# A change to a kernel

A Trainium2 kernel in raw Bass. Each change is traced through the code before it is run; then its result is given, and at the end why.

## The inputs

The reference program's inputs, by name, type and shape:

~~~text
L0_attn_x: float32 [4, 1024, 128]
L0_attn_wq: float32 [128, 128]
L0_attn_wk: float32 [128, 128]
L0_attn_wv: float32 [128, 128]
L0_attn_wo_w: float32 [128, 128]
L0_attn_wo_b: float32 [128]
L0_ffn_gate_w: float32 [128, 8]
L0_ffn_gate_b: float32 [8]
L0_ffn_w1: float32 [8, 128, 512]
L0_ffn_b1: float32 [8, 512]
L0_ffn_w2: float32 [8, 512, 128]
L0_ffn_b2: float32 [8, 128]
L1_attn_Wq: float32 [128, 128]
L1_attn_Wk: float32 [128, 128]
L1_attn_Wv: float32 [128, 128]
L1_attn_Wo: float32 [128, 128]
L1_ffn_w_gate: float32 [352, 128]
L1_ffn_w_up: float32 [352, 128]
L1_ffn_w_down: float32 [128, 352]
~~~

## The kernel

This version passes the check below. Parts that the changes do not touch are left out, as marked.

~~~python
import math
import struct
from contextlib import ExitStack
import concourse.bass as bass
from concourse import mybir
P = 128
HALF = 512
TH = HALF // P
DK = 8
G = 4
NG = 4
T = 8
NH = 2
E, FC = 8, 4
BLK = 16
NB = 4
PHASES = [(0, 0), (0, 1), (1, 0), (0, 2), (1, 1), (0, 3), (1, 2), (1, 3)]
PHASE_OF = {lb: p for p, lb in enumerate(PHASES)}
STEPS = [[(g, qh, kt) for g in range(NG) for qh in range(NH) for kt in range(T)],
         [(g, qh, kt) for g in range(NG) for qh in range(NH) for kt in range(TH * (qh + 1))]]
QUADS = [[(g, qt, kh) for g in range(NG) for qt in range(T)
          for kh in range(NH if layer == 0 else 1 + qt // TH)] for layer in range(2)]
NT = 2 * T + E - 1
RING = 7
AHEAD = 12
LEAD = 26
W_STEPS, X_STEPS = 12, 4
POOL_STEPS = 8
class Plan:
    def __init__(self):
        self.slots = []
        self.start = []
        self.place = {}
        at = LEAD + AHEAD
        for layer, b in PHASES:
# ... lines 36 to 38 left out
        for p, (layer, b) in enumerate(PHASES):
            i = self.start[p]
            for s in STEPS[layer]:
                self.slot(i)["step"] = (p,) + s
                self.slot(i + 1)["pv"] = (p,) + s
                g, qh, kt = s
                if kt == self.kts(p, qh) - 1:
                    self.slot(i + 1)["out"] = (p, g, qh)
                    self.force(i + 2, ("fin", p, g, qh))
                i += 1
            i = self.start[p] - AHEAD
            for q in QUADS[layer]:
                self.slot(i)["quad"] = (p,) + q
                g, qt, kh = q
                if qt % TH == TH - 1 and kh == (NH - 1 if layer == 0 else qt // TH):
                    self.slot(i)["combine"] = (p, g, qt // TH)
                    self.force(i + 1, ("mtr", p, g, qt // TH))
                    self.slot(i + 2)["sp"].append(("rows", p, g, qt // TH))
                i += 1
        self.prepare(0, 0)
        self.weights(12)
        for p, (layer, b) in enumerate(PHASES):
            if layer == 0:
                self.finish(p)
                if p:
                    self.tiles(p)
            else:
                self.finish(p)
            if p + 1 < len(PHASES):
                if PHASES[p + 1][0] == 0:
                    self.prepare(p + 1, self.start[p] + 2 if p else self.gated[p] + T + 2,
                                 self.projected[p - 1] + 1 if p else 0)
                    if p == 0:
                        self.tiles(p)
                else:
                    lead = max(self.start[p], self.done[PHASE_OF[0, PHASES[p + 1][1]]]) + 1
                    self.prepare(p + 1, lead)
        self.number()
    def kts(self, p, qh):
        return T if PHASES[p][0] == 0 else TH * (qh + 1)
    def slot(self, i):
        while len(self.slots) <= i:
            self.slots.append(dict(step=None, pv=None, out=None, quad=None, combine=None, xs=[], act=[],
                                   late=[], pool=[], sp=[], small=[[] for _ in range(4)]))
        return self.slots[i]
    def force(self, i, event):
        self.slot(i)["xs"].append(event)
        return i
    def put(self, i, event, most=2):
        while len(self.slot(i)["xs"]) >= most:
            i += 1
        return self.force(i, event)
    def chain(self, key, i, steps, every=1):
        place = max(self.place.get(key, 0), 4 * i)
        at = []
        for e in steps:
            self.slot(place // 4)["small"][place % 4].append(e)
            at.append(place // 4)
            place += every
        self.place[key] = place
        return at
    done = {}
    projected = {}
    def finish(self, p):
        layer, b = PHASES[p]
        i = self.start[p] + len(STEPS[layer]) + 2
        if layer == 0:
            for h in range(NH):
                self.put(i - 12 + 2 * h, ("cT", p, h))
        for h in range(NH):
            i = self.put(i, ("of", p, h))
        for h in range(NH):
            i = self.put(i + 1, ("fp", p, h))
        self.projected[p] = i
        self.done[p] = max(self.done.get(p, 0), i + 1)
        if layer == 1:
            self.done[p] = max(self.done[p], self.ffn_done[p] + 1)
            self.slot(self.done[p])["sp"].append(("put", b))
        return i
    ffn_done = {}
    moved = 0
    def tiles(self, p):
        layer, b = PHASES[p]
        i = self.gated[p]
        for c in range(2 * T):
            self.slot(i + 1 + c // 2)["pool"].append(("scatter", p, c))
        first = max(i + 3 + T, self.moved + 1)
        for n in range(2):
            self.slot(max(i + 1 + T, self.moved + 1))["sp"].append(("wt", p, n))
            self.slot(max(i + 2 + T, self.moved + 1))["sp"].append(("xs", p, n))
        to = {0: self.start[1] + 6, 1: self.start[3] - 4, 2: self.start[5] - 4, 3: self.start[6] - 8}[b]
        i = first
        for n in range(NT):
            i = max(i, first + n * (to - first) // NT)
            i = self.put(i, ("gx", p, n))
            if n + 2 < NT:
                self.slot(i + 1)["sp"].append(("xs", p, n + 2))
            j = self.put(i + 1, ("unit", p, n))
            j = self.put(j + 1, ("y", p, n))
            self.slot(j + 1)["sp"].append(("ys", p, n))
            if n + 2 < NT:
                self.slot(j + 1)["sp"].append(("wt", p, n + 2))
        self.moved = j + 1
        i = j + 2
        for k in range(2):
            for t in range(T):
                i = max(i, j + 2)
                self.slot(i + t // 3)["pool"].append(("gather", p, k, t))
            i = self.chain("comb", i + T // 3 + 2, [("comb", p, k, h) for h in range(NH)], 2)[-1] + 1
        self.done[p] = max(self.done.get(p, 0), i + 1)
    gated = {}
    def weights(self, i):
        at = self.chain("w", i, [("wq", k) for k in range(W_STEPS)])[-1]
        at = max(at, self.start[0] - 6)
        for m in range(3):
            at = self.put(at + 1, ("wT", m))
    def prepare(self, p, at, flip=0):
        layer, b = PHASES[p]
        if layer == 0 and b:
            self.slot(max(0, at - 3))["sp"].append(("x", b))
        i = self.chain("ln", at, [("stats", p, t) for t in range(0, T, 2)]
                       + [("means", p, t) for t in range(0, T, TH)] + [("var", p)])[-1]
        self.slot(i)["pool"].append(("rstd", p))
        i = self.chain("ln", i + 1, [("norm", p, t) for t in range(0, T, 2)])[-1]
        i = max(i, flip - 1)
        for h in range(NH):
            i = self.put(i + 1, ("xT", p, h), 3)
        first = i
        for q in range(2):
            for h in range(NH):
                if layer == 0:
                    i = self.put(i + 1, ("pj", p, q, h, "a"), 3)
                    i = self.put(i, ("pj", p, q, h, "b"), 3)
                    if p:
                        self.slot(i)["pool"].append(("sum", p, q, h))
                        self.slot(i + 1)["pool"].append(("rem", p, q, h))
                    else:
                        self.slot(i + 1)["small"][3].append(("rem", p, q, h))
                    self.slot(i + 1)["act"].append(("hi", p, q, h))
                    self.slot(i + 1)["late"].append(("mid", p, q, h))
                else:
                    i = self.put(i + 1, ("pj", p, q, h, ""), 3)
                    self.slot(i + 1)["act"].append(("mid", p, q, h))
                self.slot(i + 2)["pool"].append(("lo", p, q, h))
            self.slot(i + 3)["sp"].append(("store", p, q))
        for g in range(NG):
            for q in range(2):
                self.slot(i + 6 + g)["sp"].append(("load", p, q, g))
        if layer == 0:
            j = self.put(i + 1 if p else self.start[0] + 2, ("lg", p))
        for h in range(NH):
            i = self.put(i + 1, ("v", p, h))
        if layer == 0:
            j = self.chain("gate", j + 1, [("best", p, t) for t in range(0, T, 2)]
                           + [("which", p, t) for t in range(0, T, 2)] + [("diff", p)])[-1]
            self.slot(j)["late"].append(("gates", p))
            j = self.chain("gate", j + 1, [(k, p) for k in ("soft0", "soft1", "soft2", "hits", "scan", "weigh", "cw")])[-1]
            j = self.put(j + 1, ("rt", p))
            j = self.chain("gate", j + 1, [(k, p) for k in ("need", "round", "ends", "starts", "place", "own",
                                                            "posf", "pos", "past", "upto", "whose")])[-1]
            self.gated[p] = max(i, j)
        else:
            for h in range(NH):
                j = self.chain("fp4", first + 1, [("xq", p, h, k) for k in range(X_STEPS)])[-1]
                i = max(i, self.rounding(j + 1, ("xq", p, h)))
                i = self.put(i + 1, ("xqT", p, h))
            for t in range(T):
                i = self.put(i + 1, ("gu", p, t, 0))
                i = self.put(i, ("gu", p, t, 1))
                j = self.chain("fp4", i + 1, [("hq", p, t, k) for k in range(X_STEPS)])[-1]
                k = self.rounding(j + 1, ("hq", p, t))
                k = self.put(k + 1, ("turn", p, t))
                self.ffn_done[p] = self.put(k + 1, ("down", p, t))
                i = max(i, j + 1)
    def rounding(self, i, what):
        i = max(i, self.place.get("pool", 0))
        self.slot(i)["late"].append(("abs",) + what)
        for k in range(0, POOL_STEPS, 2):
            i += 1
            self.slot(i)["pool"].append(("round",) + what + (k,))
        self.place["pool"] = i
        self.place["fp4"] = 4 * (i + 1)
        return i
    def number(self):
        self.steps, self.quads, self.outs, self.mtrs, self.combines, self.masks = {}, {}, {}, {}, {}, {}
        self.xs, self.by, self.fins, self.ring = {}, {}, {}, []
        self.parts, self.parts0, self.pools = {}, {}, {}
        self.at = {"E": {}, "M": {}, "X": {}}
        taken = {"A": 0, "D": 0}
        mid = 0
        for s in self.slots:
            if s["step"] is not None:
                self.steps[s["step"]] = len(self.steps)
                p, g, qh, kt = s["step"]
                if PHASES[p][0] == 1 and kt // TH == qh:
                    self.masks[s["step"]] = len(self.masks)
            if s["quad"] is not None:
                self.quads[s["quad"]] = len(self.quads)
            if s["out"] is not None:
                self.outs[s["out"]] = len(self.outs)
            if s["combine"] is not None:
                self.combines[s["combine"]] = len(self.combines)
            for pair in range(2):
                for kind, key, n in (("E", s["step"], self.steps), ("M", s["quad"], self.quads)):
                    if key is not None:
                        for j in (2 * pair, 2 * pair + 1):
                            k = 4 * n[key] + j
                            self.at[kind][k] = len(self.ring)
                            self.ring.append((kind, k))
            for e in s["xs"]:
                who = "D" if e[0] in ("pj", "lg", "rt", "mtr", "fin", "gu", "down", "fp") else "A"
                k = len(self.xs)
                self.xs[e] = k
                self.by[e] = (who, taken[who])
                taken[who] += 1
                self.at["X"][k] = len(self.ring)
                self.ring.append(("X", e))
                if e[0] == "fin":
                    self.fins[e[1:]] = len(self.fins)
                if e[0] == "mtr":
                    self.mtrs[e[1:]] = len(self.mtrs)
                if e[0] == "pj" and e[4] != "a":
                    self.parts[e[1:4]] = len(self.parts)
                    if e[4] == "b":
                        self.parts0[e[1:4]] = len(self.parts0)
            for e in s["pool"]:
                if e[0] == "round" and e[-1] == POOL_STEPS - 2:
                    self.pools[e[1:-1]] = len(self.pools)
    def bank(self, kind, k):
        return self.at[kind][k] % RING
PLAN = Plan()
def two_layer_block(nc, x, wqa0, wqb0, wka0, wkb0, wv0, wo0, gate_w, gate_b, w1, b1, w2, b2wo,
                    wq1, wk1, wv1, wo1, wg, wu, wd, rope_c, rope_s, ident_d, diag_d, expert_d, out,
                    scratch):
    f32, bf16, u32 = mybir.dt.float32, mybir.dt.bfloat16, mybir.dt.uint32
    ALU, ACT, X = mybir.AluOpType, mybir.ActivationFunctionType, mybir.AxisListType.X
    plan = PLAN
    B, S, D = x.shape
    H = NG * G
    F = w1.shape[2]
    F1 = wg.shape[0]
    FH = F1 // 2
    FC1 = -(-F1 // P)
    FL = F1 - (FC1 - 1) * P
    SCALE = 1.0 / math.sqrt(DK)
    EPS = 1e-5
    VW = 10
    VC = DK + 1
    OW = 32
    MROW = 6 * DK
    ROWS = MROW + 2
    NEG = -1e30
    ONES = struct.unpack("f", struct.pack("I", 0x3F803F80))[0]
    NX = 3
    SPLIT, SHIFT = 2.0 ** 22 + 1.0, 1.5 * 2.0 ** 22
    WHOLE = 1.5 * 2.0 ** 23
    ctx = ExitStack()
    with ctx:
        def sb(name, shape, dt=f32):
            return ctx.enter_context(nc.sbuf_tensor(name, shape, dt))
        def ps(name, width):
            return ctx.enter_context(nc.psum_tensor(name, [P, width], f32))
        def sem(name):
            return ctx.enter_context(nc.semaphore(name))
        names = ["wqa0", "wqb0", "wka0", "wkb0", "wv0", "wo0", "wq1", "wk1", "wv1", "wo1"]
        W = {n: sb("s_" + n, [P, D]) for n in names}
# ... lines 305 to 340 left out
        QX = [sb(f"QX{i}", [P, NH, H // 2, HALF], bf16) for i in range(2)]
        KX = [sb(f"KX{i}", [P, H // 2, S], bf16) for i in range(2)]
        VX = [sb(f"VX{i}", [P, T, H * VW]) for i in range(2)]
        PR = sb("PR", [P, 2, G * HALF])
        mparts = [sb(f"mparts{i}", [P, NH, G * TH, NH]) for i in range(2)]
        mneg = sb("mneg", [P, G * TH])
        mT = sb("mT", [G * TH, 2, P], bf16)
# ... lines 348 to 362 left out
        before = sb("before", [P, E * 2 * T + E])
# ... lines 364 to 378 left out
        NBK = (2 * FC1 * D + F1) // BLK
# ... lines 380 to 389 left out
        s_wq = sem("s_wq")
        s_e, s_ex, s_m, s_mr = sem("s_e"), sem("s_ex"), sem("s_m"), sem("s_mr")
        s_x, s_freed = sem("s_x"), {"A": sem("s_xA"), "D": sem("s_xD")}
        s_pv, s_oT = sem("s_pv"), sem("s_oT")
        s_ng, s_row = sem("s_ng"), sem("s_row")
        s_var, s_rstd, s_xn = sem("s_var"), sem("s_rstd"), sem("s_xn")
# ... lines 396 to 407 left out
        def keys(t, h, lo, hi, rows):
            r = 64 * (h % 2)
            return t[r:r + rows, h // 2, lo:hi]
        def queries(t, h, lo, hi, rows):
            r = 64 * (h % 2)
            return t[r:r + rows, lo // HALF, h // 2, lo % HALF:(hi - 1) % HALF + 1]
        xs = [nc.dram_tensor(f"rows_in{i}", (NT * P, D), f32, kind="Internal").ap() for i in range(2)]
        ys = [nc.dram_tensor(f"rows_out{i}", (NT * P, D), f32, kind="Internal").ap() for i in range(2)]
# ... lines 416 to 419 left out
        PARTS = ((0, 0, 1, 1, 0, 2), (0, 1, 0, 1, 2, 0))
# ... lines 421 to 426 left out
]
# ... lines 428 to 436 left out
        def tile(p, n):
            return NT * PHASES[p][1] + n
        def tile_before(N, k):
            return PHASE_OF[0, (N - k) // NT], (N - k) % NT
        def mm(dst, lhsT, rhs, start=True, stop=True, **kw):
            return nc.tensor.matmul(dst, lhsT, rhs, start=start, stop=stop, **kw)
        def turn(dst, src):
            return nc.tensor.transpose(dst, src, ident[0:src.shape[0], 0:src.shape[0]])
        def copy(dst, src):
            return nc.scalar.activation(dst, src, ACT.Copy)
        def flat(t, i):
            return t[:, TH * i:TH * i + TH, :].rearrange("p t d -> p (t d)")
        def blocks(t):
            return t.rearrange("p (n k) -> p n k", k=BLK)
        def wide(t, n):
            return t[:, 0:n // BLK].rearrange("p (n o) -> p n o", o=1).to_broadcast([P, n // BLK, BLK])
        def bank(e):
            return ring[plan.bank("X", plan.xs[e])]
        def filled(e):
            return plan.xs[e] + 1
        def freed(e):
            who, k = plan.by[e]
            return s_freed[who], k + 1
        def sums(n):
            return hid[n % 2][:, :] if n in (2, 3) else ra[:, n % 2, :]
        def left(n):
            return oT[n % 2][:, :] if n in (2, 3) else rb[:, n % 2, :]
        def quantized(w):
            if w[0] == "xq":
                return flat(xn[1], w[2]), flat(xn[1], w[2]), HALF
            return hs[:, :], hq[:, :], F1
        with nc.Block() as block:
            @block.sync
            def _(sp):
# ... lines 471 to 483 left out
                for i in range(2):
                    sp.dma_start(xs[i].rearrange("(n p) d -> p n d", p=P),
                                 diag[:, 0:D].rearrange("p (o d) -> p o d", o=1).to_broadcast([P, NT, D])).then_inc(s_zd, 16)
                for s in plan.slots:
                    for e in s["sp"]:
# ... lines 489 to 493 left out
                        if e[0] == "store":
                            _, p, q = e
                            n = plan.parts[p, q, NH - 1] + 1
                            for a, s_part in enumerate((s_hi, s_mid, s_lo)):
                                sp.wait_ge(s_part, n)
# ... lines 499 to 501 left out
                        if e[0] == "load":
                            _, p, q, g = e
                            if g == 0:
                                sp.wait_ge(s_scr[q], 96 * (p + 1))
                                sp.wait_ge(s_pre, 7 if p else 5)
                                if p >= 2:
                                    sp.wait_ge(s_e, 4 * (plan.steps[(p - 2,) + STEPS[PHASES[p - 2][0]][-1]] + 1))
                            hs_ = slice(G // 2 * g, G // 2 * g + G // 2)
                            for o in range(2):
                                rows_ = slice(64 * o, 64 * o + MROW)
                                if q == 1:
                                    sp.dma_start(KX[p % 2][rows_, hs_, :], set_rows[p % 2][q][o][:, hs_, :]
                                                 ).then_inc(s_op[g], 16)
                                    continue
                                for qh in range(NH):
                                    sp.dma_start(QX[p % 2][rows_, qh, hs_, :],
                                                 set_rows[p % 2][q][o][:, hs_, HALF * qh:HALF * qh + HALF]
                                                 ).then_inc(s_op[g], 16)
                        if e[0] == "rows":
                            _, p, g, qh = e
                            sp.wait_ge(*freed(("mtr", p, g, qh)))
                            for o in range(2):
                                for a in range(2):
                                    r = 64 * o + MROW + a
                                    dst = QX[p % 2][r:r + 1, qh, G // 2 * g:G // 2 * g + G // 2, :]
                                    sp.dma_start(dst.rearrange("o h (q n) -> o (h q) n", n=P),
                                                 mT[G // 2 * TH * o:G // 2 * TH * o + G // 2 * TH, a, :]).then_inc(s_row, 16)
                        if e[0] == "wt":
                            _, p, n = e
                            b, N = PHASES[p][1], tile(p, n)
# ... lines 532 to 542 left out
                            sp.dma_start(b1r[N % 2][:, :], b1[:, bass.ds(ex * FC, FC)]).then_inc(s_wt[N % 2], 16)
                        if e[0] == "xs":
                            _, p, n = e
                            b, N = PHASES[p][1], tile(p, n)
                            sp.wait_ge(s_sc[b], 16 * 2 * T)
                            if N >= 2:
                                sp.wait_ge(s_x, filled(("gx",) + tile_before(N, 2)))
                            sp.dma_start(xg[N % 2][:, :], xs[b % 2][P * n:P * n + P, :]).then_inc(s_xg[N % 2], 16)
                        if e[0] == "ys":
                            _, p, n = e
                            b, N = PHASES[p][1], tile(p, n)
                            sp.wait_ge(*freed(("y", p, n)))
                            if b >= 2 and n == 0:
                                for k in range(2):
                                    sp.wait_ge(s_yg[k], 16 * T * (b - 1))
                            sp.dma_start(ys[b % 2][P * n:P * n + P, :], yb[N % 2][:, :]).then_inc(s_ys[N % 2], 16)
                        if e[0] == "put":
                            b = e[1]
                            p = PHASE_OF[1, b]
                            sp.wait_ge(*freed(max([("fp", p, NH - 1), ("down", p, T - 1)], key=plan.xs.get)))
                            sp.dma_start(out_v[b], xr[b % NX][:, :, :]).then_inc(s_out[b], 16)
                for b in range(B):
                    sp.wait_ge(s_out[b], 16)
                for q in range(2):
                    sp.wait_ge(s_scr[q], 96 * len(PHASES))
                for g in range(NG):
                    sp.wait_ge(s_op[g], 96 * len(PHASES))
                sp.wait_ge(s_row, 64 * len(plan.mtrs))
                for i in range(2):
                    sp.wait_ge(s_ys[i], 16 * (NT * B // 2))
                    sp.wait_ge(s_wt[i], 48 * (NT * B // 2))
            @block.gpsimd
            def _(pool):
                nc.gpsimd.memset(minus_half[:, :], -0.5).then_inc(s_set, 1)
                nc.gpsimd.memset(raw, 0.0).then_inc(s_clr, 1)
                nc.gpsimd.memset(mparts[1][:, :, :, :], NEG).then_inc(s_pre, 1)
                for i in range(2):
                    nc.gpsimd.memset(cw[i][:, :, :], 1.0).then_inc(s_pre, 1)
                def clear(i):
                    nc.gpsimd.memset(KX[i][:, :, :].rearrange("p h n -> p (h n)").bitcast(f32), ONES).then_inc(s_pre, 1)
                    nc.gpsimd.memset(VX[i][:, :, :], 1.0).then_inc(s_pre, 1)
                nc.gpsimd.memset(one[:, :], 1.0).then_inc(s_rc, 1)
                nc.gpsimd.memset(upper[:, :], -1.0).then_inc(s_rc, 1)
                nc.gpsimd.memset(reset[:, :], 1.0).then_inc(s_rc, 1)
                pool.wait_ge(s_rc, 3)
                nc.gpsimd.affine_select(out=upper[:, :], in_=upper[:, :], compare_op=ALU.is_ge, fill=0.0, base=0,
                                        pattern=[[-1, P]], channel_multiplier=1).then_inc(s_rc, 1)
                nc.gpsimd.memset(reset[:, :].rearrange("p (e c) -> p e c", e=E)[:, :, 0:1], 0.0).then_inc(s_rc, 1)
                clear(0)
                rounds = lows = 0
                for s in plan.slots:
                    for e in s["pool"]:
                        if e[0] == "rstd":
                            p = e[1]
                            pool.wait_ge(s_var, p + 1)
                            nc.gpsimd.tensor_tensor(rstd[:, :], var[:, :], minus_half[:, :], ALU.pow).then_inc(s_rstd, 1)
                        if e[0] in ("sum", "rem", "lo"):
                            _, p, q, h = e
                            n = plan.parts[p, q, h]
                            half = slice(HALF * h, HALF * h + HALF)
                        if e[0] == "sum":
                            pool.wait_ge(*freed(("pj", p, q, h, "b")))
                            nc.gpsimd.tensor_tensor(sums(n), sums(n), left(n),
                                                    ALU.add).then_inc(s_sum, 1)
                        if e[0] == "rem":
                            pool.wait_ge(s_hi, n + 1)
                            nc.gpsimd.tensor_tensor(left(n), sums(n), parts[:, q, 0, half],
                                                    ALU.subtract).then_inc(s_rem, 1)
                        if e[0] == "lo":
                            pool.wait_ge(s_mid, n + 1)
                            nc.gpsimd.tensor_tensor(parts[:, q, 2, half], left(n), parts[:, q, 1, half],
                                                    ALU.subtract).then_inc(s_lo, 1)
                            lows += 1
                            if lows == 4:
                                clear(1)
                        if e[0] == "scatter":
                            _, p, c = e
                            b = PHASES[p][1]
                            if c == 0:
                                pool.wait_ge(s_pos, b + 1)
                                pool.wait_ge(s_zd, 32)
                                if b >= 2:
                                    for i in range(2):
                                        pool.wait_ge(s_xg[i], 16 * ((NT * (b - 1) + 1 - i) // 2))
                            nc.gpsimd.indirect_dma_start(xs[b % 2], bass.IndirectOffsetOnAxis(at[b % 2][:, c:c + 1], 0),
                                                         xn[0][:, c % T, :], None).then_inc(s_sc[b], 16)
                        if e[0] == "gather":
                            _, p, k, t = e
                            b = PHASES[p][1]
                            if k == 0 and t == 0:
                                for i in range(2):
                                    pool.wait_ge(s_ys[i], 16 * ((NT * (b + 1) + 1 - i) // 2))
                            if t == 0:
                                pool.wait_ge(s_lo, lows)
                            if t == 0 and (k or b):
                                pool.wait_ge(s_comb, 2 * b + k)
                            c = T * k + t
                            nc.gpsimd.indirect_dma_start(yg[:, D * t:D * t + D], None, ys[b % 2],
                                                         bass.IndirectOffsetOnAxis(at[b % 2][:, c:c + 1], 0)
                                                         ).then_inc(s_yg[k], 16)
                        if e[0] == "round":
                            w, k0 = e[1:-1], e[-1]
                            n = plan.pools[w]
                            _, dst, width = quantized(w)
                            y, b_ = yq[:, 0:width], bq[:, 0:width]
                            for k in (k0, k0 + 1):
                                if k == 0:
                                    pool.wait_ge(s_ab, n + 1)
                                    ins = nc.gpsimd.tensor_scalar(b_, b_, 1.0, None, ALU.max)
                                if k == 1:
                                    pool.wait_ge(s_pl, rounds)
                                    if w[0] == "hq" and w[2]:
                                        pool.wait_ge(s_x, filled(("turn", w[1], w[2] - 1)))
                                    ins = nc.gpsimd.tensor_scalar(dst, b_, SPLIT, None, ALU.mult)
                                if k in (2, 3):
                                    pool.wait_ge(s_pl, rounds)
                                    ins = nc.gpsimd.tensor_tensor(b_, dst, b_, ALU.subtract)
# ... lines 660 to 675 left out
            def _(act):
                act.wait_ge(s_set, 1)
                copy(warm[:, :], minus_half[:, 0:1])
                def exps(s, js):
                    if s["step"] is None:
                        return
                    p, g, qh, kt = s["step"]
                    if js[0] == 0 and plan.steps[s["step"]] == 0:
                        act.wait_ge(s_wD, 16 * len(loads_d))
                        copy(identb[:, :], ident[:, :]).then_inc(s_later, 1)
                        copy(laterb[:, :], diag[:, HALF - P:HALF]).then_inc(s_later, 1)
                    n = plan.steps[s["step"]]
                    off = 0 if PHASES[p][0] == 0 else max(0, P * (kt - TH * qh))
                    if n == 0:
                        act.wait_ge(s_x, filled(("wT", 2)))
                    if n >= 2:
                        act.wait_ge(s_pv, n - 1)
                    for j in js:
                        k = 4 * n + j
# ... lines 695 to 698 left out
                for s in plan.slots:
                    exps(s, (0, 1))
                    if s["out"] is not None:
                        k = plan.outs[s["out"]]
                        act.wait_ge(s_pv, plan.steps[s["pv"]] + 1)
                        if k == 0:
                            act.wait_ge(s_lo, 4)
# ... lines 706 to 721 left out
                    for e in s["xs"]:
                        if plan.by[e][0] == "A" or e[0] == "gu" or (e[0] == "pj" and e[4] == ""):
                            act.wait_ge(s_x, filled(e))
                        src = bank(e)
                        if e[0] == "xT":
                            _, p, h = e
                            layer, b = PHASES[p]
                            copy(flip[:, HALF * h:HALF * h + HALF], src[:, :]).then_inc(s_freed["A"], 1)
                        if e[0] == "pj" and e[4] == "":
                            _, p, q, h, _ = e
                            if p:
                                act.wait_ge(s_scr[q], 96 * p)
                            copy(parts[:, q, 0, HALF * h:HALF * h + HALF], src[:, :]).then_inc(s_hi, 1)
                        if e[0] == "v":
# ... lines 736 to 738 left out
                            if p >= 2:
                                act.wait_ge(s_pv, plan.steps[(p - 2,) + STEPS[PHASES[p - 2][0]][-1]] + 1)
                            dst = VX[p % 2][:, TH * h:TH * h + TH, :].rearrange("p t (h w) -> p (t h) w", w=VW)
                            copy(dst[:, :, 0:DK], src[:, :].rearrange("p (u w) -> p u w", w=DK)).then_inc(s_freed["A"], 1)
                        if e[0] == "cT":
                            copy(cT[:, HALF * e[2]:HALF * e[2] + HALF], src[0:E + 1, :]).then_inc(s_freed["A"], 1)
                        if e[0] == "y":
                            N = tile(*e[1:])
# ... lines 747 to 749 left out
                        if e[0] == "gx":
                            N = tile(*e[1:])
# ... lines 752 to 754 left out
                        if e[0] == "unit":
                            N = tile(*e[1:])
# ... lines 757 to 778 left out
                        if e[0] == "wT":
                            if e[1] < 2:
                                copy((wgT, wuT)[e[1]][:, :], src[:, 0:F1]).then_inc(s_freed["A"], 1)
                            else:
                                copy(wdT[:, 0:FC1 - 1, :], src[:, 0:(FC1 - 1) * P])
                                copy(wdT[0:FL, FC1 - 1, :], src[0:FL, (FC1 - 1) * P:FC1 * P]).then_inc(s_freed["A"], 1)
                    for e in s["late"]:
                        if e[0] == "mid":
                            _, p, q, h = e
# ... lines 788 to 799 left out
            def _(pe):
                pe.wait_ge(s_wA, 16 * len(loads_a))
                def vacant(kind, k):
                    r = plan.at[kind][k] - RING
                    if r >= 0:
                        was, of = plan.ring[r]
                        if was == "E":
                            pe.wait_ge(s_ex, of + 1)
                        if was == "M":
                            pe.wait_ge(s_mr, of + 1)
                        if was == "X":
                            pe.wait_ge(*freed(of))
                def scores(s, pair):
                    if s["step"] is None:
                        return
                    p, g, qh, kt = s["step"]
                    n = plan.steps[s["step"]]
                    if pair == 0 and kt == 0:
                        pe.wait_ge(s_row, 64 * (plan.mtrs[p, g, qh] + 1))
                    off = 0 if PHASES[p][0] == 0 else max(0, P * (kt - TH * qh))
                    for j in (2 * pair, 2 * pair + 1):
                        vacant("E", 4 * n + j)
                    masked = s["step"] in plan.masks
                    if masked and plan.masks[s["step"]] == 0:
                        pe.wait_ge(s_later, 2)
                    for j in (2 * pair, 2 * pair + 1):
                        h, k = G * g + j, 4 * n + j
                        ins = mm(ring[plan.bank("E", k)][:, off:HALF], keys(KX[p % 2], h, P * kt, P * kt + P, ROWS),
                                 queries(QX[p % 2], h, HALF * qh + off, HALF * qh + HALF, ROWS), stop=not masked)
                        if not masked:
                            ins.then_inc(s_e, 1)
                    if masked:
                        for j in (2 * pair, 2 * pair + 1):
                            mm(ring[plan.bank("E", 4 * n + j)][:, off:off + P], laterb[:, :], identb[:, :],
                               start=False).then_inc(s_e, 1)
                def maxima(s, pair):
                    if s["quad"] is None:
                        return
                    p, g, qt, kh = s["quad"]
                    n = plan.quads[s["quad"]]
                    if pair == 0 and qt == 0 and kh == 0:
                        pe.wait_ge(s_op[g], 96 * (p + 1))
                    w = HALF if PHASES[p][0] == 0 else min(HALF, P * (qt + 1) - HALF * kh)
# ... lines 843 to 848 left out
                for s in plan.slots:
                    scores(s, 0)
                    maxima(s, 0)
                    if s["pv"] is not None:
                        p, g, qh, kt = s["pv"]
                        n = plan.steps[s["pv"]]
                        last_kt = plan.kts(p, qh) - 1
                        off = 0 if PHASES[p][0] == 0 else max(0, P * (kt - TH * qh))
                        if g == 0 and qh == 0 and kt == 0:
                            for h in range(NH):
                                pe.wait_ge(*freed(("v", p, h)))
                        if n == 0:
                            pe.wait_ge(s_zero, 1)
                        pe.wait_ge(s_ex, 4 * (n + 1))
                        if kt == 0 and plan.outs[p, g, qh]:
                            pe.wait_ge(s_oT, plan.outs[p, g, qh])
                        for j in range(G):
                            h = G * g + j
                            ins = mm(pO[OW * j:OW * j + VC, off:HALF], VX[p % 2][:, kt, VW * h:VW * h + VC],
                                     PR[:, n % 2, HALF * j + off:HALF * j + HALF],
                                     start=kt == 0, stop=kt == last_kt, skip_group_check=True)
                        ins.then_inc(s_pv, 1)
                    scores(s, 1)
                    maxima(s, 1)
                    for e in s["xs"]:
                        vacant("X", plan.xs[e])
                        dst = bank(e)
                        if e[0] == "xT":
# ... lines 877 to 889 left out
                        if e[0] == "lg":
                            p = e[1]
                            pe.wait_ge(s_wB, 16 * len(loads_b))
                            pe.wait_ge(*freed(("xT", p, NH - 1)))
                            for t in range(T):
                                ins = mm(dst[:, E * t:E * t + E], flip[:, P * t:P * t + P], gw[:, :])
# ... lines 896 to 903 left out
                        if e[0] == "rt":
                            p = e[1]
                            pe.wait_ge(s_scan, PHASES[p][1] + 1)
                            n = E * 2 * T
                            mm(dst[:, 0:n], one[:, :], runs[:, :], stop=False, skip_group_check=True)
                            mm(dst[:, 0:n], upper[:, :], hit[:, :], start=False, skip_group_check=True)
                            ins = mm(dst[:, n:n + E], one[:, :],
                                     runs[:, :].rearrange("p (e c) -> p e c", e=E)[:, :, 2 * T - 1], start=False,
                                     skip_group_check=True)
                        if e[0] == "cT":
# ... lines 914 to 918 left out
                        if e[0] == "gx":
                            N = tile(*e[1:])
                            pe.wait_ge(s_xg[N % 2], 16 * (N // 2 + 1))
                            ins = turn(dst[:, 0:P], xg[N % 2][:, :])
                        if e[0] == "unit":
                            N = tile(*e[1:])
# ... lines 925 to 928 left out
                        if e[0] == "y":
                            N = tile(*e[1:])
# ... lines 931 to 942 left out
                        if e[0] == "of":
                            _, p, h = e
                            pe.wait_ge(*freed(("fin", p, NG - 1, NH - 1)))
                            for t in range(TH):
                                ins = turn(dst[:, P * t:P * t + P], otok[:, TH * h + t, :])
                        if e[0] == "fp":
# ... lines 949 to 954 left out
                            for t in range(TH):
# ... lines 956 to 958 left out
                                if layer == 0:
                                    ins = mm(dst[:, P * t:P * t + P], cT[:, P * tt:P * tt + P], b2s[:, :], start=False)
                        if e[0] == "xqT":
                            _, p, h = e
# ... lines 963 to 965 left out
                        if e[0] == "gu":
                            _, p, t, half = e
                            pe.wait_ge(*freed(("xqT", p, NH - 1)))
                            for i, w in enumerate((wgT, wuT)):
                                ins = mm(dst[:, FH * i:FH * i + FH], xqT[:, P * t:P * t + P],
# ... lines 971 to 995 left out
            def _(dve):
# ... lines 997 to 999 left out
                def own():
                    if counted:
                        dve.wait_ge(s_dve, counted)
                def count(ins):
                    nonlocal counted
                    counted += 1
                    ins.then_inc(s_dve, 1)
                def link(ins):
                    count(ins)
                    own()
                def maxima(s, js):
                    if s["quad"] is None:
                        return
                    p, g, qt, kh = s["quad"]
                    layer = PHASES[p][0]
                    for j in js:
                        k = 4 * plan.quads[s["quad"]] + j
                        w = HALF if layer == 0 else min(HALF, P * (qt + 1) - HALF * kh)
                        dst = mparts[layer][:, qt // TH, TH * (2 * (j % 2) + j // 2) + qt % TH, kh:kh + 1]
                        src = ring[plan.bank("M", k)]
                        dve.wait_ge(s_m, k + 1)
                        if layer == 0 or P * (qt + 1) > HALF * (kh + 1):
                            v.tensor_reduce(dst, src[:, 0:w], axis=X, op=ALU.max).then_inc(s_mr, 1)
                        else:
                            if k >= 2:
                                dve.wait_ge(s_mr, k - 1)
                            v.tensor_tensor_reduce(out=junk[k % 2][:, 0:w], in0=src[:, 0:w],
                                                   in1=diag[:, HALF - w:HALF], scale=1.0, scalar=NEG,
                                                   op0=ALU.add, op1=ALU.max, accum_out=dst).then_inc(s_mr, 1)
                def weight_step(k):
                    b_, d_, y = raw_b, raw, raw_y
# ... lines 1031 to 1054 left out
                ROUTING = ("soft0", "soft1", "soft2", "hits", "scan", "need", "round", "ends", "starts", "place", "own",
                           "posf", "pos", "past", "upto", "whose", "weigh", "cw")
                def small_step(e):
# ... lines 1058 to 1072 left out
                    if kind == "var":
                        own()
                        v.tensor_scalar(var[:, :], mv[:, :, 1], EPS, None, ALU.add).then_inc(s_var, 1)
                    if kind == "norm":
                        dve.wait_ge(s_rstd, p + 1)
                        if e[2] == 0 and b:
                            was = PHASE_OF[layer, b - 1]
                            dve.wait_ge(s_x, filled((("xT", "xqT")[layer], was, NH - 1)))
                            if layer == 0:
                                dve.wait_ge(s_sc[b - 1], 16 * 2 * T)
# ... lines 1083 to 1165 left out
                    if kind == "whose":
                        own()
                        if b >= 2:
                            last = tile(PHASE_OF[0, b - 2], NT - 1)
                            for N in (last - 1, last):
                                dve.wait_ge(s_wt[N % 2], 48 * (N // 2 + 1))
                        v.tensor_scalar(whose[b % 2][:, :], upto[:, :], E - 1.0, None, ALU.min).then_inc(s_pos, 1)
                    if kind == "weigh":
                        own()
# ... lines 1175 to 1179 left out
                    if kind == "cw":
                        own()
                        if b >= 2:
                            dve.wait_ge(s_x, filled(("cT", PHASE_OF[0, b - 2], NH - 1)))
                        w4 = past[:, :, :].rearrange("p n e -> p (n e)")[:, 0:P].rearrange("p (e i t) -> p i t e", e=E, i=2)
                        v.tensor_tensor(cw[b % 2][:, :, 0:E], w4[:, 0], w4[:, 1], ALU.add).then_inc(s_cw, 1)
# ... lines 1186 to 1239 left out
                for s in plan.slots:
# ... lines 1241 to 1244 left out
                    if s["combine"] is not None:
                        layer = PHASES[s["combine"][0]][0]
                        dve.wait_ge(s_mr, 4 * (plan.quads[s["quad"]] + 1))
                        v.tensor_reduce(mneg[:, :], mparts[layer][:, s["combine"][2], :, :], axis=X, op=ALU.max,
                                        negate=True).then_inc(s_ng, 1)
# ... lines 1250 to 1252 left out
                    for e in s["xs"]:
# ... lines 1254 to 1283 left out
                        if e[0] == "fin":
# ... lines 1285 to 1287 left out
                            if p and g == 0 and qh == 0:
                                dve.wait_ge(s_x, filled(("of", p - 1, NH - 1)))
                            dst = otok[:, TH * qh:TH * qh + TH, G * DK * g:G * DK * g + G * DK]
                            inv = linv[:, :, :].rearrange("p q (j o) -> p q j o", o=1).to_broadcast([P, TH, G, DK])
# ... lines 1292 to 1318 left out
def kernel(**inputs):
# ... lines 1320 to 1323 left out
    D, S, E = 128, 1024, 8
# ... lines 1325 to 1353 left out
    for name, v in arrays.items():
        v = arrays[name] = np.ascontiguousarray(v)
        args.append(nc.dram_tensor("in_" + name, v.shape, mybir.dt.from_np(v.dtype), kind="ExternalInput").ap())
    out = nc.dram_tensor("out_0", a["L0_attn_x"].shape, mybir.dt.float32, kind="ExternalOutput").ap()
    scratch = nc.dram_tensor("scratch", (2, 2, 16, 6, 8, S), mybir.dt.bfloat16, kind="Internal").ap()
# ... lines 1359 to 1362 left out
~~~

## The check

Each version is built for the chip and then run in the instruction-level simulator with its race detector on. The run must end, and the outputs must be finite and agree with the reference within bounds. A version can fail by a data race, a semaphore race, a deadlock, NaN or inf, wrong values, a read of memory that it has not written, or a refusal by the build. The simulator fills memory that was never written with NaN and refuses most reads of bytes that still belong to an earlier tile.

## Change 1, to the kernel above

~~~diff
--- before.py
+++ after.py
@@ -66,7 +66,7 @@
                 self.finish(p)
             if p + 1 < len(PHASES):
                 if PHASES[p + 1][0] == 0:
-                    self.prepare(p + 1, self.start[p] + 2 if p else self.gated[p] + T + 2,
+                    self.prepare(p + 1, self.start[p] + 2 if p else self.gated[p] + 2 * T + 2,
                                  self.projected[p - 1] + 1 if p else 0)
                     if p == 0:
                         self.tiles(p)
@@ -121,12 +121,12 @@
         layer, b = PHASES[p]
         i = self.gated[p]
         for c in range(2 * T):
-            self.slot(i + 1 + c // 2)["pool"].append(("scatter", p, c))
-        first = max(i + 3 + T, self.moved + 1)
+            self.slot(i + 1 + c)["pool"].append(("scatter", p, c))
+        first = max(i + 3 + 2 * T, self.moved + 1)
         for n in range(2):
-            self.slot(max(i + 1 + T, self.moved + 1))["sp"].append(("wt", p, n))
-            self.slot(max(i + 2 + T, self.moved + 1))["sp"].append(("xs", p, n))
-        to = {0: self.start[1] + 6, 1: self.start[3] - 4, 2: self.start[5] - 4, 3: self.start[6] - 8}[b]
+            self.slot(max(i + 1 + 2 * T, self.moved + 1))["sp"].append(("wt", p, n))
+            self.slot(max(i + 2 + 2 * T, self.moved + 1))["sp"].append(("xs", p, n))
+        to = {0: self.start[1] - 2, 1: self.start[3] - 4, 2: self.start[5] - 4, 3: self.start[6] - 8}[b]
         i = first
         for n in range(NT):
             i = max(i, first + n * (to - first) // NT)
@@ -143,8 +143,8 @@
         for k in range(2):
             for t in range(T):
                 i = max(i, j + 2)
-                self.slot(i + t // 3)["pool"].append(("gather", p, k, t))
-            i = self.chain("comb", i + T // 3 + 2, [("comb", p, k, h) for h in range(NH)], 2)[-1] + 1
+                self.slot(i + t)["pool"].append(("gather", p, k, t))
+            i = self.chain("comb", i + T + 1, [("comb", p, k, h) for h in range(NH)], 2)[-1] + 1
         self.done[p] = max(self.done.get(p, 0), i + 1)
     gated = {}
     def weights(self, i):
@@ -590,6 +590,11 @@
                 nc.gpsimd.memset(reset[:, :].rearrange("p (e c) -> p e c", e=E)[:, :, 0:1], 0.0).then_inc(s_rc, 1)
                 clear(0)
                 rounds = lows = 0
+                def pace(s):
+                    if s["pv"] is not None:
+                        pool.wait_ge(s_pv, plan.steps[s["pv"]] + 1)
+                    elif s["quad"] is not None:
+                        pool.wait_ge(s_mr, 4 * (plan.quads[s["quad"]] + 1))
                 for s in plan.slots:
                     for e in s["pool"]:
                         if e[0] == "rstd":
@@ -618,6 +623,7 @@
                         if e[0] == "scatter":
                             _, p, c = e
                             b = PHASES[p][1]
+                            pace(s)
                             if c == 0:
                                 pool.wait_ge(s_pos, b + 1)
                                 pool.wait_ge(s_zd, 32)
@@ -629,6 +635,7 @@
                         if e[0] == "gather":
                             _, p, k, t = e
                             b = PHASES[p][1]
+                            pace(s)
                             if k == 0 and t == 0:
                                 for i in range(2):
                                     pool.wait_ge(s_ys[i], 16 * ((NT * (b + 1) + 1 - i) // 2))
~~~

### Trace

1. The hunks in order.
- `prepare(p + 1, ...)` for p = 0 moves from `gated[0] + T + 2` to `gated[0] + 2 * T + 2`, 8 slots later.
- `tiles`: scatters go one per slot instead of two. `first` and the first `wt`/`xs` move 8 slots later, and `to` for b = 0 drops from `start[1] + 6` to `start[1] - 2`.
- Gathers go one per slot, with the comb chain at `i + T + 1` instead of `i + T // 3 + 2`. This touches `yg`, `s_yg`, `s_comb` and `done[p]`.
- A new `pace(s)` on gpsimd waits on `s_pv` or `s_mr`. It is called before each scatter and gather.

2. Phase starts. `at = LEAD + AHEAD` = 38. The step counts are 64 (layer 0) and 48 (layer 1). The lines that fill `start` are left out. With phases back to back, as the per-slot single `step` and `quad` entries suggest, the starts are 38, 102, 166, 214, and so on. Quads begin 12 slots earlier: phase 0 at 26, phase 1 at 90, phase 2 at 154.

3. `gated[0]`. In `prepare(0, 0)`, `lg` is put at 40. The gate chain from 41 takes places 164..172 (slot 43), and the next seven steps take 176..182 (slot 45). `rt` is at 46, and eleven more steps take 188..198 (slot 49). So `gated[0] = 49`, and the scatters of block 0 now sit in slots 50..65.

4. Does the late `prepare(1)` miss phase 1's quads at 90? It starts at 67. Stats through var end in slot 68, norms in 69, and `xT` is at 70 and 71. `pj` pairs are at 72, 73, 74, 75, with `lo` up to 77 and stores at 76 and 78. Loads are at 75 + 6 + g = 81..84, before 90. Norm at 69 waits `s_sc[0]` at 256, and the last scatter is in slot 65. This closes. `lg` and one `v` are at 76, the other `v` at 77, and `rt` at 82, giving `gated[1] = 85`.

5. Does `pace` itself form a cycle at the first scatters? Slot 50 waits for the pv of slot 50. PE at slots up to 50 needs exps, DVE work, and pool products from slots 1..9 (rstd, lo), all ahead of it in pool order. At slot 65 the next pool event that others need is `rstd` for phase 1 in slot 68, consumed by DVE in slot 69. No pool event later than the scatter is needed by the pv of its own slot, so this closes for block 0.

6. Where do the tiles of block 0 land? `first = 49 + 3 + 16 = 68` and `to = 100`, so 23 tiles with 69 `xs` events aim at 32 slots. `put` allows two events per slot. Already there:
- `xT`, `pj`, `lg`, `v`, `rt` in 70..77 and 82 (71 also has a `fin`);
- `fin` at 79, 87, 95, 103, 111;
- `mtr` at 90, 98, 106, 114 (82 holds `mtr` and `rt`);
- `cT` at 92 and 94, `of` twice at 104, `fp` at 105 and 106.

First trips: tile 0 has gx 68, unit 69, y 70. Tile 1 has gx 69, but slots 70..76 are full, so unit is at 77 and y at 78. Tile 2 is gx 78, unit 79, y 80.
Middle: tile 11 is gx 96, unit 97, y 98. Tile 15 is gx 102, unit 103, y 105.
Last: tile 16 is gx 107, tile 20 is gx 113, unit 114, y 115, and tile 22 is gx 116, unit 117, y 118.
Cross-check by capacity: slots 68..118 offer 102 places and other events take 31, leaving 71. The tiles take 69 of these, so the end at 118 is a packing limit and not the `to` target.
Hence j = 118 and `moved = 119`.

7. Does tight packing break the double buffers? `unit` n+2 needs `wt` n+2, issued by sync in slot y_n + 1. Tile 12: unit 97, y of tile 10 at 95, so `wt` at 96. Tile 22: unit 117, y of tile 20 at 115, so `wt` at 116. The order holds throughout.

8. Gathers of block 0. For k = 0, i = 120 and slots are 120..127. Comb is chained at 120 + 9 = 129, places 516 and 518, both slot 129, so i = 130. For k = 1, slots are 130..137, comb is at 139, and i = 140. `done[0] = 141`. The old formula would put comb at i + 4, five slots earlier per k.

9. `prepare(2)` for (1, 0): `lead = max(self.start[p], self.done[...]) + 1` = max(102, 141) + 1 = 142. The "ln" chain runs places 568..574 (slot 143) and norms 576..579 (slot 144). `xT` goes in 145 and 146. The four layer-1 `pj` go to 147, 148, 149, 150; the limit of 3 leaves room even where tiles(1) filled two. Stores are at 151 and 153, and `self.slot(i + 6 + g)["sp"]` puts the loads at 156..159.

10. What needs those loads? Phase 2's first quad is in slot 154. There `maxima(s, 0)` runs `pe.wait_ge(s_op[g], 96 * (p + 1))`, so `s_op[0]` must reach 288. Each phase adds 6 DMAs of 16 per g, so phases 0 and 1 give 192, and the missing 96 are the loads sync reaches in slot 156.

11. Can sync still reach slot 156 while PE stands at slot 154? Phase 1's last quad is index 63, slot 153. Its combine forces `("mtr", 1, 3, 1)` into the `xs` of slot 154 and `("rows", 1, 3, 1)` into sync slot 155. `rows` begins with `sp.wait_ge(*freed(("mtr", p, g, qh)))`, an increment that follows the PE transpose of slot 154. PE runs `maxima(s, 0)` before `for e in s["xs"]`, so that transpose is queued behind the `s_op[0]` wait.
PE waits for the load in sync slot 156. Sync waits in slot 155 for the `mtr` which PE issues later in slot 154. Neither can move, as an engine's stream is sequential and blocks at its wait.

12. Was there room before? Loads had to be in sync slot 154 or earlier, so `lead` had to be at most 140. The slower gathers add 10 slots. The later, crowded tiles end at 118 instead of near the old target of 108. Together they push `lead` to 142. The margin missed is two slots, so a gap between phases in the unseen plan lines would shift it.

13. Remaining places. The new waits add no increments and name existing semaphores that only rise. The lines on `yg` storage and `comb` are left out. The gather still waits `s_comb` and `s_lo` at t = 0. No new operand is introduced.

14. Ranking: the cycle of steps 10 and 11 depends only on issue order, so it is met on every schedule at phase 2's first quad. No earlier certain fault was found. The forecast is a deadlock between PE and sync, with the unseen phase-start lines as the main uncertainty.

Verdict before the run: it deadlocks (chance of passing: 12 in 100).

### Result

The version deadlocked.

~~~text
DeadlockException: Deadlock detected!
simulate(): machine quiescent with 21 timeline(s) still parked — deadlock:
  core 0 I-1179: parked on SemWait { wait: SyncWait { sync_type: semaphore, id: 122, ant_name: Some("s_xD"), wait_mode: sem_ge_imm, wait_value: Some(56), wait_reg: None }, receive_overhead_ns: 0 }
  core 0 I-14532: parked on SemWait { wait: SyncWait { sync_type: semaphore, id: 137, ant_name: Some("s_op0"), wait_mode: sem_ge_imm, wait_value: Some(288), wait_reg: None }, receive_overhead_ns: 12 }
  core 0 I-26227: parked on SemWait { wait: SyncWait { sync_type: semaphore, id: 118, ant_name: Some("s_m"), wait_mode: sem_ge_imm, wait_value: Some(513), wait_reg: None }, receive_overhead_ns: 11 }
  core 0 I-3575: parked on SemWait { wait: SyncWait { sync_type: semaphore, id: 162, ant_name: Some("s_ab"), wait_mode: sem_ge_imm, wait_value: Some(2), wait_reg: None }, receive_overhead_ns: 35 }
[cut]
~~~

## Trying a fix

Steps 10 and 11 found it: `s_op0` at 288 is PE before phase 2's first quad, and `s_xD` at 56 is sync before `rows` of `mtr` (1, 3, 1). A repair can recover step 12's two slots. Each `comb` can directly follow its last gather, keeping one gather per slot.

~~~diff
--- before.py
+++ after.py
@@ -145,5 +145,5 @@
                 i = max(i, j + 2)
                 self.slot(i + t)["pool"].append(("gather", p, k, t))
-            i = self.chain("comb", i + T + 1, [("comb", p, k, h) for h in range(NH)], 2)[-1] + 1
+            i = self.chain("comb", i + T, [("comb", p, k, h) for h in range(NH)], 2)[-1] + 1
         self.done[p] = max(self.done.get(p, 0), i + 1)
     gated = {}
~~~

Block 0's combs move to slots 128 and 137, `done[0]` to 139 and `lead` to 140. The last `pj` is then in 148, and the load for g = 0 in sync slot 154, ahead of `rows` in 155. Its store needs nothing beyond slot 151. Gathers and `pace` stay. The margin is zero slots, and left-out comb lines or later phases, crowded by the slower gathers, could hide another fault; phase 7 appears to have room. Chance of passing: 72 in 100.

The patched version deadlocked.

~~~text
DeadlockException: Deadlock detected!
simulate(): machine quiescent with 23 timeline(s) still parked — deadlock:
  core 0 I-18564: parked on DeviceAcquire { device: Engine { engine: PE, component: WAIT_STAGE }, role: OTHER, parts: DeviceParts { mask: 65535, mode: 0 } }
  core 0 I-18564: parked on SemWait { wait: SyncWait { sync_type: semaphore, id: 119, ant_name: Some("s_mr"), wait_mode: sem_ge_imm, wait_value: Some(1027), wait_reg: None }, receive_overhead_ns: 29 }
  core 0 I-18565: parked on DeviceAcquire { device: Engine { engine: PE, component: WAIT_STAGE }, role: OTHER, parts: DeviceParts { mask: 65535, mode: 0 } }
  core 0 I-18567: parked on DeviceAcquire { device: Engine { engine: PE, component: WAIT_STAGE }, role: OTHER, parts: DeviceParts { mask: 65535, mode: 0 } }
[cut]
~~~

### A second try, on top of the first

The first fault is gone: PE has passed phase 2's loads, and a hidden fault shows. In the printed, cut message PE waits for `s_mr` at 1027. Phases 0 to 3 hold 240 quads, so this is quad 256, phase 4, slot 282. There DVE likely waits in `norm` of phase 5 for `rstd`, pool slot 281. Pool can be held before it: `round` of `hq` t waits for `turn` t - 1, which `put` may push past it. Slots 280 and 282 are full with `of`, `fp` and `mtr`, and tile events likely fill 278 to 283, so `turn` slips behind PE's wait. The change's later block 1 gathers shifted phase 4's rounds there. A repair must place each `hq` chain no earlier than the previous `turn`; delaying the chain keeps chain, `abs` and next `gu` in order.

~~~diff
--- before.py
+++ after.py
@@ -203,10 +203,11 @@
                 i = max(i, self.rounding(j + 1, ("xq", p, h)))
                 i = self.put(i + 1, ("xqT", p, h))
+            turned = 0
             for t in range(T):
                 i = self.put(i + 1, ("gu", p, t, 0))
                 i = self.put(i, ("gu", p, t, 1))
-                j = self.chain("fp4", i + 1, [("hq", p, t, k) for k in range(X_STEPS)])[-1]
+                j = self.chain("fp4", max(i + 1, turned), [("hq", p, t, k) for k in range(X_STEPS)])[-1]
                 k = self.rounding(j + 1, ("hq", p, t))
-                k = self.put(k + 1, ("turn", p, t))
+                k = turned = self.put(k + 1, ("turn", p, t))
                 self.ffn_done[p] = self.put(k + 1, ("down", p, t))
                 i = max(i, j + 1)
~~~

The `hq` chain now starts at or after the slot of the previous `turn`, so its first `round` lies at least two slots behind that `turn`, and pool no longer waits for a later PE slot in any phase. No count or buffer changes. The feed-forward work of a crowded phase moves a few slots, which can shift later `put` events. The culprit is inferred from a cut message and left-out DVE lines, so another wait could still close a cycle. Chance of passing: 70 in 100.

The patched version passed the check.

The pass confirms that both patches together close the cycles; none was run on a chip. They cure and keep one gather per slot and `pace`, giving up a slot before each `comb` and some `hq` overlap. That DVE waited in `norm`, and that pool was held at `round` for `turn`, was inferred: the cut message prints neither wait, and lines of the DVE loop are left out. The pass fits this account but does not prove it. "A repair must place each `hq` chain" is too strong: placing `round` behind `turn` meets the printed wait. `lead` at 140 has no spare slot; loads could be tied to the first quad.

## Why change 1 failed

Each engine's waits block its sequential stream, so a load has to stand ahead of any wait that only its blocked consumer can satisfy. In the passing kernel the tiles of block 0 end at 111 instead of 118, and the two `comb` chains come ten slots sooner in all; together this puts `lead` at 125 and keeps phase 2's loads ahead. The rule comes from the code. A chip would likely hang too; the Trainium skill's page on debugging hangs names unsatisfiable semaphore waits as a cause. Not run.

The second fault, as inferred, follows the same rule on gpsimd. `put` slides `turn` past full slots, while the `hq` chain and its `round` events keep their own places. Nothing in the plan tied the two; only free slots kept `turn` ahead of the next tile's `round`. Once it slips behind a PE wait that needs later pool work, the streams can lock.

The trace in hindsight. Steps 9 to 11 decided the first fault, and its message settles the doubt about `start`: phases back to back fit the counts.

Step 5 is false in "pool products from slots 1..9": the `pj` events of phase 0 go to slots 5..8 and `lo` to `i + 2`, so the last is in slot 10. It is still ahead of the scatter in slot 50, so the conclusion holds.

Step 6 leaves out the `mtr` in slot 74, which its two `pj` fill already, so no place changes. Step 12's "near the old target of 108" was an estimate; the old plan packs to `j` = 111. Neither delay suffices alone for this cycle: at `j` = 118 the old gathers give `lead` 132, and the slower gathers after `j` = 111 give 135, both within 140.

The trace stopped at phase 2's first quad. It did not follow the shift into phase 4, where the first try's run deadlocked. The patched version, with `hq` held behind `turn`, passed.

To carry over. When a change delays events in a static slot plan, carry the new slots through to every dependent event, in later phases too, and compare them with the slot of its first consumer. Then look on the supplying queue for an earlier wait that only the blocked consumer can satisfy.
